# A change to a kernel

A Trainium2 kernel in Tile. Each change is traced through the code before it is run; then its result is given, and at the end why.

## The inputs

From the reference program:

~~~python
kernel_name = 'mk_gnn_resnorm_d1_gnn_r8_c74cbb'
_drawn_inputs = setup_inputs
def setup_inputs(seed: int=0):
    np.random.seed(seed)
    _w = jnp.asarray
    def _rec_inputs():
        import jax
        import jax.numpy as jnp
        _gk = jax.random.key(seed)
        x = -0.0003713 + 1 * jax.random.normal(jax.random.fold_in(_gk, 1), (6250, 256), jnp.float32)
        src = jax.random.randint(jax.random.fold_in(_gk, 2), (100000,), 0, 6250, jnp.int32)
        dst = jnp.minimum((6250 * jax.random.uniform(jax.random.fold_in(_gk, 3), (100000,)) ** 2.0).astype(jnp.int32), 49999)
        _o = jnp.argsort(dst, stable=True)
        src = src[_o]
        dst = dst[_o]
        edge_attr_64 = 0.000189758 + 1.00013 * jax.random.normal(jax.random.fold_in(_gk, 12), (100000, 64), jnp.float32)
        return (x, src, dst, edge_attr_64)
    x, src, dst, edge_attr_64 = _rec_inputs()
    def _L0_gnn_setup():
        import jax, jax.numpy as jnp
        import numpy as np
        N_NODES = 6250
        N_EDGES = 100000
        NODE_IN = 256
        EDGE_OUT = 64
        GLOBAL_IN = 128
        NODE_OUT = 256
        HIDDEN = 512
        N_GRAPHS = 64
        key = jax.random.key(seed)
        ks = jax.random.split(key, 8)
        x = jax.random.normal(ks[0], (N_NODES, NODE_IN), dtype=jnp.float32)
        edge_index = jax.random.randint(ks[1], (2, N_EDGES), 0, N_NODES, dtype=jnp.int64)
        edge_attr = jax.random.normal(ks[2], (N_EDGES, EDGE_OUT), dtype=jnp.float32)
        u = jax.random.normal(ks[3], (N_GRAPHS, GLOBAL_IN), dtype=jnp.float32)
        batch = jnp.sort(jax.random.randint(ks[4], (N_NODES,), 0, N_GRAPHS, dtype=jnp.int64))
        in_dim = NODE_IN + EDGE_OUT + GLOBAL_IN
        b1s = 1.0 / np.sqrt(in_dim)
        b2s = 1.0 / np.sqrt(HIDDEN)
        W1 = jax.random.uniform(ks[5], (in_dim, HIDDEN), dtype=jnp.float32, minval=-b1s, maxval=b1s)
        b1 = jnp.zeros((HIDDEN,), dtype=jnp.float32)
        W2 = jax.random.uniform(ks[6], (HIDDEN, NODE_OUT), dtype=jnp.float32, minval=-b2s, maxval=b2s)
        b2 = jnp.zeros((NODE_OUT,), dtype=jnp.float32)
        return {'x': x, 'edge_index': edge_index, 'edge_attr': edge_attr, 'u': u, 'batch': batch, 'W1': W1, 'b1': b1, 'W2': W2, 'b2': b2}
    _L0_gnn_all = _L0_gnn_setup()
    _L0_gnn_in = {k: v for k, v in _L0_gnn_all.items() if k in ('u', 'W1', 'b1', 'W2', 'b2')}
    del _L0_gnn_all
    return {'x': x, 'src': src, 'dst': dst, 'edge_attr_64': edge_attr_64, 'L0_gnn_u': _L0_gnn_in['u'], 'L0_gnn_W1': _L0_gnn_in['W1'], 'L0_gnn_b1': _L0_gnn_in['b1'], 'L0_gnn_W2': _L0_gnn_in['W2'], 'L0_gnn_b2': _L0_gnn_in['b2']}
def setup_inputs(seed=0):
    import zlib
    import numpy as np
    out = dict(_drawn_inputs(seed))
    spreads = {'L0_gnn_b1': (0.0, 0.1), 'L0_gnn_b2': (0.0, 0.1)}
    factors = {}
    for name, (base, spread) in spreads.items():
        noise = np.random.default_rng([zlib.crc32(name.encode()), seed]).standard_normal(out[name].shape)
        drawn = base * np.exp(spread * noise) if base else spread * noise
        out[name] = jnp.asarray(drawn.astype(out[name].dtype))
    for name, factor in factors.items():
        out[name] = (out[name] * factor).astype(out[name].dtype)
    return out
~~~

## The kernel

This version passes the check below. Parts that the changes do not touch are left out, as marked.

~~~python
from contextlib import ExitStack
import concourse.bass as bass
import concourse.tile as tile
from concourse import mybir
from concourse._compat import with_exitstack
F32 = mybir.dt.float32
BF16 = mybir.dt.bfloat16
I32 = mybir.dt.int32
I16 = mybir.dt.int16
F32R = mybir.dt.float32r
AF = mybir.ActivationFunctionType
# ... lines 12 to 18 stand in the diff
SETS = (3, 3, 3, 4)
# ... lines 20 to 26 stand in the diff
@with_exitstack
def gnn_resnorm_kernel(ctx: ExitStack, tc: tile.TileContext, xt, x, src, edge_attr, u, W1, b1, W2, b2, out):
    nc = tc.nc
    N, D = x.shape
    E, EC = edge_attr.shape
    HID = W1.shape[1]
    GU = u.shape[1]
    KX = D // P
    NH = HID // P
    C = EC + 1
    NT = -(-N // P)
    LAST = N - (NT - 1) * P
    FULL = E // P
    REST = E - FULL * P
    ET = FULL + (REST > 0)
    NBLK = sum(SETS)
    RT = NBLK * BLK
    DT = ET - RT
    ROWS = (P + 1) * NT
    SPARE = ROWS
    TR = -(-(ROWS + P) // P)
    HALF = -(-NT // 2)
    SL = PI * CAP
    NOV = OVC * CAP
    EPS = 1e-5
    assert BP <= P and SL <= P and BLK % T8 == 0 and D <= 512 and GU == P and EC == 64
    assert NT % 2 and NT + OVC <= 2 * PI and NT * CAP + NOV <= 256
    const = ctx.enter_context(tc.tile_pool(name="const", bufs=1))
    dram = ctx.enter_context(tc.tile_pool(name="dram", bufs=1, space=bass.MemoryType.DRAM))
    edge_scope = ctx.enter_context(ExitStack())
# ... lines 57 to 64 stand in the diff
    if REST:
        nc.sync.dma_start(src_d[:REST, DT - 1 :], src[FULL * P :].rearrange("(p o) -> p o", o=1))
    nc.sync.dma_start(src_r, srcr[:, :RT])
    acc = const.tile([P, 2 * HALF, C], F32)
    tables = [dram.tile([TR * P, C], F32, name=f"table{k}") for k in range(NTAB)]
    ZR = next(d for d in range(TR // 3, 0, -1) if TR % d == 0)
    zero = acc.rearrange("p t c -> p (t c)")[:, : ZR * C]
    nc.gpsimd.memset(zero, 0.0)
    def clear(k):
        nc.scalar.dma_start(
            tables[k].rearrange("(p k r) c -> p k (r c)", p=P, r=ZR),
            zero[:, None, :].to_broadcast([P, TR // ZR, ZR * C]),
        )
    ident = const.tile([P, P], F32)
# ... lines 79 to 85 stand in the diff
    )
    nc.vector.tensor_copy(identb, ident)
    CODE = 0x4000
    row_d = const.tile([P, DT], F32)
    away_d = const.tile([P, DT], F32)
    code_d = const.tile([P, DT, 2], I16)
    spare = const.tile([P, 1], F32)
    nc.gpsimd.iota(spare, pattern=[[0, 1]], base=SPARE, channel_multiplier=1, allow_small_or_imprecise_dtypes=True)
# ... lines 94 to 100 stand in the diff
        nc.vector.scalar_tensor_tensor(f, t, 2.0, g, op0=ALU.mult, op1=ALU.add)
    nc.vector.tensor_scalar(ia[:, :DT], src_d, P - 1, None, op0=ALU.bitwise_and)
    nc.vector.tensor_scalar(ib[:, :DT], src_d, 7, None, op0=ALU.arith_shift_right)
    place_of(ib[:, :DT], fa[:, :DT])
    nc.vector.tensor_scalar(row_d, ia[:, :DT], float(NT), float(NT), op0=ALU.mult, op1=ALU.add)
    nc.vector.tensor_add(row_d, row_d, fa[:, :DT])
    nc.vector.tensor_scalar(
        code_d, row_d[:, :, None].to_broadcast([P, DT, 2]), float(CODE), None, op0=ALU.add
    )
    code_db = code_d.rearrange("p t c -> p (t c)").bitcast(BF16).rearrange("p (t c) -> p t c", c=2)
# ... lines 111 to 117 stand in the diff
        nc.sync.dma_start(codes[t0 : t0 + n, :], cs[:n, :])
    nc.vector.tensor_scalar(away_d, row_d, -1.0, spare, op0=ALU.mult, op1=ALU.add)
    for k in range(NTAB):
        clear(k)
    nc.gpsimd.memset(tmp, 1.0)
    nc.gpsimd.affine_select(
        out=tmp, in_=tmp, compare_op=ALU.is_gt, fill=0.0, base=0, pattern=[[1, P]], channel_multiplier=-1
    )
    nc.vector.tensor_copy(before, tmp)
# ... lines 127 to 131 left out
    NB = NT + NT % 2
# ... lines 133 to 136 left out
    powc = const.tile([P, 1], BF16)
# ... lines 138 to 140 left out
    slots = const.tile([P, 2, CAP, PI], BF16)
# ... lines 142 to 153 left out
    slot_iota(slots[:, 1, :, NT - HALF : HALF + OVC // 2], 2 * CAP, 1, NT * CAP)
    iota_n = iota_bf("iota_n", P, 1)
    buck = const.tile([P, RT, 2], BF16)
    tail = const.tile([P, RT, 4], BF16)
    left = const.tile([P, RT], BF16)
    nc.vector.tensor_scalar(ib, src_r, 7, None, op0=ALU.arith_shift_right)
    nc.vector.tensor_copy(buck, ib[:, :, None].to_broadcast([P, RT, 2]))
    nc.vector.tensor_scalar(ia, src_r, P - 1, None, op0=ALU.bitwise_and)
    nc.gpsimd.memset(tail[:, :, 0], 1.0)
# ... lines 163 to 190 stand in the diff
    b2r = const.tile([P, D], F32)
# ... lines 192 to 280 stand in the diff
                bounds_check=ROWS + P - 1,
                oob_is_err=True,
                compute_op=ALU.add,
# ... lines 284 to 319 stand in the diff
        while b >= SETS[i]:
# ... lines 321 to 529 stand in the diff
    eps = const.tile([P, 1], F32)
    nc.vector.memset(eps, EPS)
    MT = 8
    def merge(t0):
        n = min(MT, NT - t0)
        parts = []
        for k, tab in enumerate(tables):
            p = work.tile([P, MT, C], F32, name=f"part{k}", bufs=2)
            nc.sync.dma_start(
                p[:, :n, :], tab[NT:ROWS, :].rearrange("(p t) c -> p t c", p=P)[:, t0 : t0 + n, :]
            )
            parts.append(p)
        for k in range(0, NTAB - 1, 2):
            nc.gpsimd.tensor_add(parts[k][:, :n, :], parts[k][:, :n, :], parts[k + 1][:, :n, :])
# ... lines 544 to 552 stand in the diff
        else:
# ... lines 554 to 564 stand in the diff
        nc.vector.tensor_scalar_max(cnt[:, :nt], tot[:, :nt, EC], 1.0)
        nc.vector.reciprocal(cnt[:, :nt], cnt[:, :nt])
        nc.vector.tensor_mul(mean[:, :nt, :], tot[:, :nt, :EC], cnt[:, :nt, None].to_broadcast([P, nt, EC]))
        mp = work.tile([P, 4, 2, EC], F32R, name="mp")
        nc.scalar.activation(mp[:, :nt, 0, :], mean[:, :nt, :], AF.Copy)
        nc.vector.tensor_sub(mp[:, :nt, 1, :], mean[:, :nt, :], mp[:, :nt, 0, :].bitcast(F32))
        pt = psum.tile([P, 512], F32, name="pt", bufs=1)
        for i in range(nt):
# ... lines 573 to 579 left out
        for h in range(NH):
            ph = psum.tile([P, 512], F32, name="ph", bufs=3)
# ... lines 582 to 585 left out
            hs = hid[:, h, :n]
            nc.vector.tensor_add(hs, ph[:, :n], hs)
            up = hp[:, h, :n]
            if h % 2:
                nc.scalar.activation(hs, hs, AF.Relu)
                nc.scalar.activation(up, hs, AF.Copy)
                nc.gpsimd.tensor_sub(lp[:, h, :n], hs, up.bitcast(F32))
            else:
                nc.scalar.activation(up, hs, AF.Relu)
                nc.vector.scalar_tensor_tensor(
                    lp[:, h, :n], hs, 0.0, up.bitcast(F32), op0=ALU.max, op1=ALU.subtract
                )
# ... lines 598 to 605 stand in the diff
        for i in range(nt):
            po = psum.tile([P, D], F32, name="po", bufs=3)
            passes = [(h, a, b) for h in range(NH) for a, b in ((0, 0), (0, 1), (1, 0))]
            for k, (h, a, b) in enumerate(passes):
                nc.tensor.matmul(
                    po,
                    (lp if a else hp)[:, h, i * P : (i + 1) * P],
                    W2s[:, h, b, :],
# ... lines 614 to 621 left out
        nc.scalar.activation(sd[:, :nt], mv[:, :nt, 1], AF.Sqrt, bias=eps)
        nc.vector.reciprocal(sd[:, :nt], sd[:, :nt])
        shift = work.tile([P, 4], F32, name="shift")
        nc.vector.scalar_tensor_tensor(
            shift[:, :nt], mv[:, :nt, 0], -1.0, sd[:, :nt], op0=ALU.mult, op1=ALU.mult
        )
        for i in range(nt):
# ... lines 629 to 637 stand in the diff
            merge(4 * g + MT)
        node_late(g)
        if g:
            node_out(g - 1)
    node_out(NG - 1)
_INS = ["x", "src", "edge_attr_64", "L0_gnn_u", "L0_gnn_W1", "L0_gnn_b1", "L0_gnn_W2", "L0_gnn_b2"]
_OUTS = [((6250, 256), "float32")]
def kernel(**inputs):
    import numpy as _np
    import concourse.bacc as _bacc
    import concourse.tile as _tile
    from concourse import mybir as _mybir
# ... lines 650 to 656 stand in the diff
        args.append(nc.dram_tensor(f"in_{name}_dram", a.shape, _mybir.dt.from_np(a.dtype), kind="ExternalInput").ap())
    for i, (shape, dtype) in enumerate(_OUTS):
        dt = _mybir.dt.from_np(_np.dtype(dtype))
        args.append(nc.dram_tensor(f"out_{i}_dram", shape, dt, kind="ExternalOutput").ap())
    with _tile.TileContext(nc) as tc:
        gnn_resnorm_kernel(tc, *args)
# ... lines 663 to 665 left out
~~~

## The check

Each version is built for the chip and then run in the instruction-level simulator with its race detector on. The run must end, and the outputs must be finite and agree with the reference within bounds. A version can fail by a data race, a semaphore race, a deadlock, NaN or inf, wrong values, a read of memory that it has not written, or a refusal by the build. The simulator fills memory that was never written with NaN and refuses most reads of bytes that still belong to an earlier tile. Tile gives a tile its slot at its first write; tiles of one tag take their slots in the order in which the code first writes them, while other ready work may be reordered; a deadlock over slots is found when the kernel is built. The race detector takes semaphore waits and drains, with what follows from them, as order. Queue order serves between TensorE's matmuls and transposes, except in the row-tile case below; on another engine it does not order a compute instruction's write after an earlier compute instruction's read, whatever the distance. It also counts as data races, when nothing orders them, two engines on one PSUM bank and 32-partition quadrant, reads included; two matmuls from different row tiles of one tiling mode into one bank and quadrant; and two Pool instructions in which different Q7 cores both read or both write the same 16 partitions, the cores being counted from each operand's start partition. A wait on an engine's compute instruction covers its earlier compute instructions. Most reads of SBUF or PSUM bytes last written under another tensor's name are refused, padding included.

## Change 1, to the kernel above

~~~diff
--- before.py
+++ after.py
@@ -12,7 +12,7 @@
 ALU = mybir.AluOpType
 AX = mybir.AxisListType
 P = 128
-NTAB = 4
+NTAB = 5
 CAP = 3
 BLK = 42
 BP = BLK * CAP
@@ -20,7 +20,7 @@
 PI = 32
 OVG = 6
 OVC = 12
-KEEP = 7
+KEEP = 8
 T8 = 7
 G = 7
 W = 196
@@ -57,8 +57,8 @@
     psum = edge_scope.enter_context(tc.tile_pool(name="psum", bufs=1, space=bass.MemoryType.PSUM))
     work = edge_scope.enter_context(tc.tile_pool(name="edges", bufs=2))
     srcr = src[: FULL * P].rearrange("(p t) -> p t", p=P)
-    src_d = work.tile([P, DT], I32, name="src_d", tag="sums", bufs=4)
-    src_r = work.tile([P, RT], I32, name="src_r", tag="ov", bufs=2)
+    src_d = work.tile([P, DT], I32, name="src_d", tag="sums", bufs=5)
+    src_r = work.tile([P, RT], I32, name="src_r", tag="ov", bufs=1)
     if REST:
         nc.vector.memset(src_d[:, DT - 1 :], N)
     nc.sync.dma_start(src_d[:, : FULL - RT], srcr[:, RT:])
@@ -79,7 +79,7 @@
     identb = const.tile([P, P], BF16)
     before = const.tile([P, P], BF16)
     rankm = const.tile([P, P], BF16)
-    tmp = work.tile([P, P], F32, name="tmp", tag="rest_d")
+    tmp = work.tile([P, P], F32, name="tmp", tag="rest_d", bufs=1)
     nc.gpsimd.memset(ident, 0.0)
     nc.gpsimd.affine_select(
         out=ident, in_=ident, compare_op=ALU.not_equal, fill=1.0, base=0, pattern=[[-1, P]], channel_multiplier=1
@@ -94,7 +94,7 @@
     ia = work.tile([P, RT], I32, name="ia", tag="L", bufs=3)
     ib = work.tile([P, RT], I32, name="ib", tag="L", bufs=3)
     fa = work.tile([P, RT], F32, name="fa", tag="L", bufs=3)
-    fb = work.tile([P, RT], F32, name="fb", tag="ov", bufs=2)
+    fb = work.tile([P, RT], F32, name="fb", tag="xT", bufs=2)
     def place_of(t, f):
         g = fb[:, : t.shape[-1]]
         nc.vector.tensor_scalar(g, t, float(HALF), float(-NT), op0=ALU.is_ge, op1=ALU.mult)
@@ -111,7 +111,7 @@
     codes = dram.tile([DT, P], BF16, name="codes")
     for t0 in range(0, DT, P):
         n = min(P, DT - t0)
-        pc = psum.tile([P, P], BF16, name="pr", tag="pv", bufs=2)
+        pc = psum.tile([P, P], BF16, name="pr", tag="pv", bufs=1)
         nc.tensor.transpose(pc[:n, :], code_db[:, t0 : t0 + n, 0], identb)
         cs = work.tile([P, P], BF16, name="cs", tag="S", bufs=2)
         nc.vector.tensor_copy(cs[:n, :], pc[:n, :])
@@ -163,28 +163,9 @@
     place_of(ib, fa)
     nc.scalar.activation(tail[:, :, 1], fa, AF.Copy)
     nc.scalar.activation(tail[:, :, 2:], ia[:, :, None].to_broadcast([P, RT, 2]), AF.Copy, bias=1.0)
-    attr_r = edge_attr[: FULL * P].rearrange("(p t) c -> p t c", p=P)
-    def load_r(i):
-        a = work.tile([P, T8, EC], F32, name="attr_r", bufs=3)
-        nc.sync.dma_start(a, attr_r[:, i * T8 : (i + 1) * T8, :])
-        return a
-    def load_d(g):
-        t0 = g * G
-        n = min(G, DT - t0)
-        nf = min(n, FULL - RT - t0)
-        a = work.tile([P, G, EC], F32, name="attr_d", bufs=2)
-        c = work.tile([P, G, P], BF16, name="codes_b", bufs=2)
-        if nf < n:
-            nc.vector.memset(a[:, nf:n, :], 0.0)
-        if nf:
-            nc.sync.dma_start(a[:, :nf, :], attr_r[:, RT + t0 : RT + t0 + nf, :])
-        if nf < n:
-            nc.sync.dma_start(a[:REST, nf, :], edge_attr[FULL * P :, :])
-        nc.sync.dma_start(
-            c[:, :n, :],
-            codes[t0 : t0 + n, :].rearrange("(o t) e -> o t e", o=1).to_broadcast([P, n, P]),
-        )
-        return a, c
+    NG = -(-NT // 4)
+    def group(g):
+        return min(4, NT - 4 * g)
     W1x = const.tile([P, KX, HID], F32)
     W1e = const.tile([P, 2, HID], F32R)
     W2s = const.tile([P, NH, 2, D], F32R)
@@ -192,89 +173,95 @@
     hb = const.tile([P, NH], F32)
     hpre = [
         const.tile([P, NH, 4 * P], F32, name=f"hpre{g}") if g < KEEP else dram.tile([P, NH, 4 * P], F32, name=f"hpre{g}")
-        for g in range(-(-NT // 4))
+        for g in range(NG)
     ]
+    raw = {}
     def load_weights():
-        raw = work.tile([P, 2, HID], F32, name="xT", bufs=1)
-        w1e, W1u = raw[:, 0, :], raw[:, 1, :]
-        u0 = work.tile([P, 1], F32, name="u0", bufs=1)
-        b1c = work.tile([P, NH], F32, name="b1c", bufs=1)
-        nc.scalar.dma_start(W1x, W1[:D].rearrange("(k p) h -> p k h", p=P))
+        raw["w1"] = work.tile([P, 2, HID], F32, name="raw_w1", tag="xT", bufs=2)
+        raw["w2"] = work.tile([P, NH, D], F32, name="raw_w2", tag="xT", bufs=2)
+        raw["u0"] = work.tile([P, 1], F32, name="u0", bufs=1)
+        raw["b1"] = work.tile([P, NH], F32, name="b1c", bufs=1)
+        nc.sync.dma_start(W1x, W1[:D].rearrange("(k p) h -> p k h", p=P))
+        nc.sync.dma_start(raw["w1"][:, 1, :], W1[D + EC :])
+        with nc.allow_non_contiguous_dma(reason="a few hundred numbers, once"):
+            nc.sync.dma_start(raw["u0"], u[0].rearrange("(p o) -> p o", o=1))
+            nc.sync.dma_start(raw["b1"], b1.rearrange("(k p) -> p k", p=P))
         for i in range(2):
-            nc.scalar.dma_start(w1e[i * EC : (i + 1) * EC, :], W1[D : D + EC])
-        nc.scalar.activation(W1e[:, 0, :], w1e, AF.Copy)
-        nc.vector.tensor_sub(W1e[:, 1, :], w1e, W1e[:, 0, :].bitcast(F32))
-        nc.scalar.dma_start(W1u, W1[D + EC :])
-        w2 = work.tile([P, NH, D], F32, name="spill", bufs=1)
-        nc.scalar.dma_start(w2, W2.rearrange("(k p) h -> p k h", p=P))
-        nc.scalar.activation(W2s[:, :, 0, :], w2, AF.Copy)
-        nc.vector.tensor_sub(W2s[:, :, 1, :], w2, W2s[:, :, 0, :].bitcast(F32))
-        with nc.allow_non_contiguous_dma(reason="a few hundred numbers, once"):
-            nc.scalar.dma_start(u0, u[0].rearrange("(p o) -> p o", o=1))
-            nc.scalar.dma_start(b1c, b1.rearrange("(k p) -> p k", p=P))
-        nc.scalar.dma_start(b2r, b2.rearrange("(o d) -> o d", o=1).to_broadcast([P, D]))
+            nc.sync.dma_start(raw["w1"][i * EC : (i + 1) * EC, 0, :], W1[D : D + EC])
+        nc.sync.dma_start(raw["w2"], W2.rearrange("(k p) h -> p k h", p=P))
+        nc.sync.dma_start(b2r, b2.rearrange("(o d) -> o d", o=1).to_broadcast([P, D]))
+    def graph_part():
         pu = psum.tile([P, 512], F32, name="ph", bufs=1)
         for h in range(NH):
-            nc.tensor.matmul(pu[:, h : h + 1], W1u[:, h * P : (h + 1) * P], u0, start=True, stop=True)
-        nc.vector.tensor_add(hb, pu[:, :NH], b1c)
-    groups = []
-    order = []
-    for pi in range(HALF):
-        order.append(pi)
-        if pi + HALF < NT:
-            order.append(pi + HALF)
-    NG = -(-NT // 4)
-    groups = [order[4 * g : 4 * g + 4] for g in range(NG)]
-    pos = {t: i for i, t in enumerate(order)}
-    xts = {}
-    spill = {}
+            nc.tensor.matmul(
+                pu[:, h : h + 1], raw["w1"][:, 1, h * P : (h + 1) * P], raw["u0"], start=True, stop=True
+            )
+        nc.vector.tensor_add(hb, pu[:, :NH], raw["b1"])
+    def split_weights():
+        nc.scalar.activation(W1e[:, 0, :], raw["w1"][:, 0, :], AF.Copy)
+        nc.scalar.activation(W2s[:, :, 0, :], raw["w2"], AF.Copy)
+        nc.vector.tensor_sub(W1e[:, 1, :], raw["w1"][:, 0, :], W1e[:, 0, :].bitcast(F32))
+        nc.vector.tensor_sub(W2s[:, :, 1, :], raw["w2"], W2s[:, :, 0, :].bitcast(F32))
+    steps = []
+    def at(t, f, *args):
+        steps.append((t, len(steps), f, args))
+    live = {}
     def node_load(g):
-        xT = work.tile([P, KX, 512], F32, name="xT", bufs=1)
-        for i, t in enumerate(groups[g]):
-            n = P if t < NT - 1 else LAST
-            if n < P:
-                nc.vector.memset(xT[:, :, i * P + n : (i + 1) * P], 0.0)
-            nc.scalar.dma_start(
-                xT[:, :, i * P : i * P + n],
-                xt[:, t * P : t * P + n].rearrange("(k p) n -> p k n", p=P),
-            )
-        xts[g] = xT
-    def node_early(g, h):
-        n = len(groups[g]) * P
-        ph = psum.tile([P, 512], F32, name="ph", bufs=1)
-        for k in range(KX):
-            nc.tensor.matmul(
-                ph[:, :n], W1x[:, k, h * P : (h + 1) * P], xts[g][:, k, :n], start=(k == 0), stop=(k == KX - 1)
-            )
+        n = group(g) * P
+        live["xT", g] = work.tile([P, KX, 512], F32, name="xT", tag="xT", bufs=2)
+        nc.sync.dma_start(
+            live["xT", g][:, :, :n], xt[:, 4 * g * P : 4 * g * P + n].rearrange("(k p) n -> p k n", p=P)
+        )
+    def node_mm(g, h, k):
+        n = group(g) * P
+        if k == 0:
+            live["ph"] = psum.tile([P, 512], F32, name="ph", bufs=1)
+        nc.tensor.matmul(
+            live["ph"][:, :n],
+            W1x[:, k, h * P : (h + 1) * P],
+            live["xT", g][:, k, :n],
+            start=(k == 0),
+            stop=(k == KX - 1),
+        )
+    def node_bias(g, h):
+        n = group(g) * P
         if g < KEEP:
             hs = hpre[g][:, h, :n]
         else:
-            if h == 0:
-                spill[g] = work.tile([P, NH, 512], F32, name="spill", bufs=1)
-            hs = spill[g][:, h, :n]
-        nc.scalar.activation(hs, ph[:, :n], AF.Identity, bias=hb[:, h : h + 1])
-        if g >= KEEP and h == NH - 1:
-            nc.scalar.dma_start(hpre[g][:, :, :n], spill[g][:, :, :n])
+            hs = work.tile([P, 512], F32, name="spill", bufs=2)[:, :n]
+        nc.scalar.activation(hs, live["ph"][:, :n], AF.Identity, bias=hb[:, h : h + 1])
+        if g >= KEEP:
+            nc.sync.dma_start(hpre[g][:, h, :n], hs)
+    attr_r = edge_attr[: FULL * P].rearrange("(p t) c -> p t c", p=P)
     def pairs(ap, n):
         return ap.rearrange("p (a c) -> p a c", c=2)[:, None, :, :].to_broadcast([ap.shape[0], n, ap.shape[-1] // 2, 2])
-    scatters = [0]
-    def scatter(rhs, S, rows, away, n, m=P):
-        ps = psum.tile([P, G, C + 1], F32, name="ps", bufs=1)
+    def high(ap):
+        return ap.rearrange("p t c -> p (t c)").bitcast(BF16).rearrange("p (t c h) -> p t c h", c=EC, h=2)[:, :, :, 1]
+    def sum_mm(key, rhs, n, m):
+        live[key, "ps"] = ps = psum.tile([P, G, C + 1], F32, name="ps", bufs=1)
+        S = live[key, "S"]
         for i in range(n):
             parts = rhs(i)
             for k, (r, w) in enumerate(parts):
                 nc.tensor.matmul(ps[:m, i, w], S[:m, i, :m], r, start=(k == 0), stop=(k == len(parts) - 1))
-        sums = work.tile([P, G, C], F32, name="sums", bufs=4)
-        nc.scalar.activation(sums[:m, :n, :], ps[:m, :n, :C], AF.Copy)
-        move = work.tile([P, G], F32, name="move", bufs=3)
+    def sum_out(key, n, m):
+        live[key, "sums"] = sums = work.tile([P, G, C], F32, name="sums", tag="sums", bufs=5)
+        nc.scalar.activation(sums[:m, :n, :], live[key, "ps"][:m, :n, :C], AF.Copy)
+    def sum_to(key, rows, away, n, m):
+        ps = live.pop((key, "ps"))
+        move = work.tile([P, G], F32, name="move", bufs=2)
         nc.vector.scalar_tensor_tensor(
             move[:m, :n], ps[:m, :n, C], thr[:m], away[:m], op0=ALU.is_ge, op1=ALU.mult
         )
-        to = work.tile([P, G], I32, name="to", bufs=4)
+        live[key, "to"] = to = work.tile([P, G], I32, name="to", bufs=4)
         nc.vector.tensor_add(to[:m, :n], move[:m, :n], rows[:m])
+    scatters = [0]
+    def scatter(key, n, m):
+        sums, to = live.pop((key, "sums")), live.pop((key, "to"))
         for i in range(n):
+            k = scatters[0] % NTAB if scatters[0] >= 8 else scatters[0] % 2
             nc.gpsimd.indirect_dma_start(
-                out=tables[scatters[0] % NTAB],
+                out=tables[k],
                 out_offset=bass.IndirectOffsetOnAxis(ap=to[:m, i : i + 1], axis=0),
                 in_=sums[:m, i, :],
                 in_offset=None,
@@ -284,36 +271,59 @@
             )
             scatters[0] += 1
     lows = []
-    for k in range(3):
+    for k in range(2):
         lo = const.tile([P, G, C + 1], BF16, name=f"low{k}")
         nc.gpsimd.memset(lo[:, :, EC], 1.0)
         nc.gpsimd.tensor_copy(lo[:, :, C : C + 1], powc[:, None, :].to_broadcast([P, G, 1]))
         lows.append(lo)
-    def high(ap):
-        return ap.rearrange("p t c -> p (t c)").bitcast(BF16).rearrange("p (t c h) -> p t c h", c=EC, h=2)[:, :, :, 1]
-    def direct(g, loaded):
-        a, cb = loaded
+    def direct(g, t):
         t0 = g * G
         n = min(G, DT - t0)
-        r = work.tile([P, G, EC], F32, name="rest_d", bufs=2)
-        lo = lows[g % 3]
-        nc.vector.tensor_sub(r[:, :n, :], a[:, :n, :], high(a)[:, :n, :])
-        nc.vector.tensor_sub(lo[:, :n, :EC], r[:, :n, :], high(r)[:, :n, :])
-        S = work.tile([P, G, P], BF16, name="S", bufs=2)
-        nc.vector.tensor_tensor(
-            S[:, :n, :].rearrange("p t (a c) -> p t a c", c=2),
-            cb[:, :n, :].rearrange("p t (a c) -> p t a c", c=2),
-            code_db[:, t0 : t0 + n, None, :].to_broadcast([P, n, P // 2, 2]),
-            op=ALU.is_equal,
-        )
-        ah, rh = high(a), high(r)
-        scatter(
-            lambda i: [(lo[:, i, :], slice(0, C + 1)), (rh[:, i, :], slice(0, EC)), (ah[:, i, :], slice(0, EC))],
-            S,
-            row_d[:, t0 : t0 + n],
-            away_d[:, t0 : t0 + n],
-            n,
-        )
+        lo = lows[g % 2]
+        def load():
+            nf = min(n, FULL - RT - t0)
+            live["a", g] = a = work.tile([P, G, EC], F32, name="attr_d", bufs=2)
+            live["c", g] = c = work.tile([P, G, P], BF16, name="codes_b", bufs=2)
+            if nf < n:
+                nc.vector.memset(a[:, nf:n, :], 0.0)
+            nc.sync.dma_start(
+                c[:, :n, :], codes[t0 : t0 + n, :].rearrange("(o t) e -> o t e", o=1).to_broadcast([P, n, P])
+            )
+            if nf:
+                nc.sync.dma_start(a[:, :nf, :], attr_r[:, RT + t0 : RT + t0 + nf, :])
+            if nf < n:
+                nc.sync.dma_start(a[:REST, nf, :], edge_attr[FULL * P :, :])
+        def rest():
+            a = live["a", g]
+            live["r", g] = r = work.tile([P, G, EC], F32, name="rest_d", tag="rest_d", bufs=1)
+            nc.vector.tensor_sub(r[:, :n, :], a[:, :n, :], high(a)[:, :n, :])
+        def same():
+            live[g, "S"] = S = work.tile([P, G, P], BF16, name="S", tag="S", bufs=2)
+            nc.vector.tensor_tensor(
+                S[:, :n, :].rearrange("p t (a c) -> p t a c", c=2),
+                live["c", g][:, :n, :].rearrange("p t (a c) -> p t a c", c=2),
+                code_db[:, t0 : t0 + n, None, :].to_broadcast([P, n, P // 2, 2]),
+                op=ALU.is_equal,
+            )
+        def low():
+            r = live["r", g]
+            nc.vector.tensor_sub(lo[:, :n, :EC], r[:, :n, :], high(r)[:, :n, :])
+        def mm():
+            ah, rh = high(live["a", g]), high(live["r", g])
+            sum_mm(
+                g,
+                lambda i: [(lo[:, i, :], slice(0, C + 1)), (rh[:, i, :], slice(0, EC)), (ah[:, i, :], slice(0, EC))],
+                n,
+                P,
+            )
+        at(t - 16.0, load)
+        at(t - 11.0, rest)
+        at(t - 10.0, same)
+        at(t - 9.0, low)
+        at(t - 6.0, mm)
+        at(t - 4.0, sum_out, g, n, P)
+        at(t - 2.6, sum_to, g, row_d[:, t0 : t0 + n], away_d[:, t0 : t0 + n], n, P)
+        at(t, scatter, g, n, P)
     sets = [dram.tile([nb, BLK, SL, 2 * W], BF16, name=f"routed{i}") for i, nb in enumerate(SETS)]
     def routed(b):
         i = 0
@@ -321,209 +331,262 @@
             b -= SETS[i]
             i += 1
         return sets[i][b]
-    s2s = {}
-    def rank(b):
+    def rank(b, t, dt):
         t0 = b * BLK
-        rmin = work.tile([P, BLK], F32, name="rmin", bufs=2)
-        for k in range(0, BLK, 2 * T8):
-            oh = work.tile([P, 2 * T8, NB], BF16, name="oh", bufs=2)
+        small = {}
+        def hot(k):
+            if k == 0:
+                live["rmin", b] = work.tile([P, BLK], F32, name="rmin", bufs=2)
+            small["oh"] = oh = work.tile([P, 2 * T8, NB], BF16, name="oh", bufs=2)
             nc.vector.tensor_tensor(
                 oh.rearrange("p t (a c) -> p t a c", c=2),
                 pairs(iota_b, 2 * T8),
                 buck[:, t0 + k : t0 + k + 2 * T8, None, :].to_broadcast([P, 2 * T8, NB // 2, 2]),
                 op=ALU.is_equal,
             )
+        def mm(m):
+            small["pv", m] = pv = psum.tile([P, T8, NB], F32, name="pv", tag="pv", bufs=1)
+            nc.tensor.matmul(pv, rankm, small["oh"][:, m * T8 : (m + 1) * T8, :], start=True, stop=True)
+        def least(k, m):
+            nc.vector.tensor_reduce(
+                live["rmin", b][:, k + m * T8 : k + (m + 1) * T8], small["pv", m], axis=AX.X, op=ALU.min
+            )
+        def over():
+            small["over"] = o = work.tile([P, BLK], BF16, name="over", bufs=2)
+            nc.vector.tensor_scalar(o, live["rmin", b], float(CAP - 100), None, op0=ALU.is_ge)
+            small["sreg"] = s = work.tile([P, BLK], F32, name="sreg", bufs=2)
+            nc.vector.scalar_tensor_tensor(
+                s, live["rmin", b], float(NT), buck[:, t0 : t0 + BLK, 0], op0=ALU.mult, op1=ALU.add
+            )
+        def over_mm():
+            small["pw"] = pw = psum.tile([P, BLK], F32, name="pw", tag="pv", bufs=1)
+            nc.tensor.matmul(pw, before, small["over"], start=True, stop=True)
+        def column():
+            pw, o, sreg = small["pw"], small["over"], small["sreg"]
+            d = work.tile([P, BLK], F32, name="sdiff", bufs=2)
+            nc.vector.tensor_sub(d, pw, sreg)
+            nc.vector.scalar_tensor_tensor(
+                left[:, t0 : t0 + BLK], pw, float(NOV), o, op0=ALU.is_ge, op1=ALU.mult
+            )
+            nc.vector.scalar_tensor_tensor(d, d, float(NT * (CAP - 100)), o, op0=ALU.add, op1=ALU.mult)
+            live["s2", b] = s2 = work.tile([P, BLK, 2], BF16, name="s2", bufs=2)
+            nc.vector.scalar_tensor_tensor(
+                s2,
+                d[:, :, None].to_broadcast([P, BLK, 2]),
+                float(100 * NT),
+                sreg[:, :, None].to_broadcast([P, BLK, 2]),
+                op0=ALU.add,
+                op1=ALU.add,
+            )
+        for q in range(BLK // (2 * T8)):
+            k = 2 * T8 * q
+            v = t + q * dt
+            at(v, hot, k)
             for m in range(2):
-                pv = psum.tile([P, T8, NB], F32, name="pv", bufs=2)
-                nc.tensor.matmul(pv, rankm, oh[:, m * T8 : (m + 1) * T8, :], start=True, stop=True)
-                nc.vector.tensor_reduce(
-                    rmin[:, k + m * T8 : k + (m + 1) * T8], pv, axis=AX.X, op=ALU.min
+                at(v + 1.5 + 3.5 * m, mm, m)
+                at(v + 3.0 + 3.5 * m, least, k, m)
+        v = t + BLK // (2 * T8) * dt
+        at(v, over)
+        at(v + 1.5, over_mm)
+        at(v + 3.0, column)
+    def route(i, t):
+        b, k = divmod(i * T8, BLK)
+        mine = {}
+        def load():
+            mine["a"] = a = work.tile([P, T8, EC], F32, name="attr_r", bufs=3)
+            nc.sync.dma_start(a, attr_r[:, i * T8 : (i + 1) * T8, :])
+        def first():
+            mine["M"] = M = work.tile([P, T8, W], BF16, name="M", bufs=3)
+            nc.scalar.activation(M[:, :, :EC], mine["a"], AF.Copy)
+        def rest():
+            mine["r"] = r = work.tile([P, T8, EC], F32, name="rest_r", bufs=1)
+            nc.vector.tensor_sub(r, mine["a"], mine["M"][:, :, :EC])
+        def second():
+            nc.scalar.activation(mine["M"][:, :, EC : 2 * EC], mine["r"], AF.Copy)
+        def third():
+            M = mine["M"]
+            nc.vector.tensor_sub(M[:, :, 2 * EC : 3 * EC], mine["r"], M[:, :, EC : 2 * EC])
+            nc.vector.tensor_copy(M[:, :, 3 * EC :], tail[:, i * T8 : (i + 1) * T8, :])
+        def hot():
+            mine["O"] = O = work.tile([P, T8, 2 * SL], BF16, name="O", bufs=2)
+            nc.vector.tensor_tensor(
+                O.rearrange("p t (a c) -> p t a c", c=2),
+                pairs(slots.rearrange("p j r s -> p (j r s)"), T8),
+                live["s2", b][:, k : k + T8, None, :].to_broadcast([P, T8, SL, 2]),
+                op=ALU.is_equal,
+            )
+        def mm(q):
+            if q == 0:
+                mine["D"] = work.tile([P, T8, 2, W], BF16, name="D1", bufs=2)
+            mine["pd", q] = pd = psum.tile([P, 2, W], F32, name="pd", bufs=3)
+            for j in range(2):
+                nc.tensor.matmul(
+                    pd[:SL, j, :], mine["O"][:, q, j * SL : (j + 1) * SL], mine["M"][:, q, :], start=True, stop=True
                 )
-        over = work.tile([P, BLK], BF16, name="over", bufs=2)
-        nc.vector.tensor_scalar(over, rmin, float(CAP - 100), None, op0=ALU.is_ge)
-        pw = psum.tile([P, BLK], F32, name="pv", bufs=2)
-        nc.tensor.matmul(pw, before, over, start=True, stop=True)
-        sreg = work.tile([P, BLK], F32, name="sreg", bufs=2)
-        nc.vector.scalar_tensor_tensor(
-            sreg, rmin, float(NT), buck[:, t0 : t0 + BLK, 0], op0=ALU.mult, op1=ALU.add
-        )
-        d = work.tile([P, BLK], F32, name="sdiff", bufs=2)
-        nc.vector.tensor_sub(d, pw, sreg)
-        nc.vector.scalar_tensor_tensor(d, d, float(NT * (CAP - 100)), over, op0=ALU.add, op1=ALU.mult)
-        nc.vector.scalar_tensor_tensor(
-            left[:, t0 : t0 + BLK], pw, float(NOV), over, op0=ALU.is_ge, op1=ALU.mult
-        )
-        s2 = work.tile([P, BLK, 2], BF16, name="s2", bufs=2)
-        nc.vector.scalar_tensor_tensor(
-            s2,
-            d[:, :, None].to_broadcast([P, BLK, 2]),
-            float(100 * NT),
-            sreg[:, :, None].to_broadcast([P, BLK, 2]),
-            op0=ALU.add,
-            op1=ALU.add,
-        )
-        s2s[b] = s2
-    ms = {}
-    def split(i, a):
-        M = work.tile([P, T8, W], BF16, name="M", bufs=3)
-        r = work.tile([P, T8, EC], F32, name="rest_r", bufs=2)
-        nc.scalar.activation(M[:, :, :EC], a, AF.Copy)
-        nc.vector.tensor_sub(r, a, M[:, :, :EC])
-        nc.scalar.activation(M[:, :, EC : 2 * EC], r, AF.Copy)
-        nc.vector.tensor_sub(M[:, :, 2 * EC : 3 * EC], r, M[:, :, EC : 2 * EC])
-        nc.vector.tensor_copy(M[:, :, 3 * EC :], tail[:, i * T8 : (i + 1) * T8, :])
-        ms[i] = M
-    def place(i):
-        b, k = divmod(i * T8, BLK)
-        M = ms.pop(i)
-        O = work.tile([P, T8, 2 * SL], BF16, name="O", bufs=2)
-        nc.vector.tensor_tensor(
-            O.rearrange("p t (a c) -> p t a c", c=2),
-            pairs(slots.rearrange("p j r s -> p (j r s)"), T8),
-            s2s[b][:, k : k + T8, None, :].to_broadcast([P, T8, SL, 2]),
-            op=ALU.is_equal,
-        )
-        D1 = work.tile([P, T8, 2, W], BF16, name="D1", bufs=2)
-        for t in range(T8):
-            pd = psum.tile([P, 2, W], F32, name="pd", bufs=3)
-            for j in range(2):
-                nc.tensor.matmul(pd[:SL, j, :], O[:, t, j * SL : (j + 1) * SL], M[:, t, :], start=True, stop=True)
-            nc.scalar.activation(D1[:SL, t], pd[:SL], AF.Copy)
-        nc.sync.dma_start(
-            routed(b)[k : k + T8].rearrange("t s w -> s t w"), D1[:SL].rearrange("s t j w -> s t (j w)")
-        )
-    ovs = {}
-    def overflow(b):
-        ov = work.tile([P, OVC, W], BF16, name="ov", bufs=2)
-        q = routed(b).rearrange("t (r s) (j w) -> (t r) (s j) w", r=CAP, j=2)
-        nc.sync.dma_start(ov[:BP], q[:, NT : NT + OVC, :])
-        row = work.tile([P, OVC], F32, name="ov_row", bufs=2)
-        nc.vector.scalar_tensor_tensor(
-            row[:BP], ov[:BP, :, 3 * EC + 2], float(NT), ov[:BP, :, 3 * EC + 1], op0=ALU.mult, op1=ALU.add
-        )
-        nc.vector.tensor_copy(
-            ov[:BP, :, 3 * EC + 1 : 3 * EC + 2], powc[:BP, None, :].to_broadcast([BP, OVC, 1])
-        )
-        code = work.tile([P, OVC, 2], I16, name="ov_code", bufs=2)
-        nc.vector.tensor_scalar(
-            code[:BP], row[:BP, :, None].to_broadcast([BP, OVC, 2]), float(CODE), None, op0=ALU.add
-        )
-        cb = code.rearrange("p t c -> p (t c)").bitcast(BF16).rearrange("p (t c) -> p t c", c=2)
-        away = work.tile([P, OVC], F32, name="ov_away", bufs=2)
-        nc.vector.tensor_scalar(away[:BP], row[:BP], -1.0, spare[:BP], op0=ALU.mult, op1=ALU.add)
-        ovs[b] = ov, row, cb, away
-    def overflow_part(b, c0):
-        ov, row, cb, away = ovs[b]
+        def out(q):
+            nc.scalar.activation(mine["D"][:SL, q], mine.pop(("pd", q))[:SL], AF.Copy)
+        def store():
+            nc.sync.dma_start(
+                routed(b)[k : k + T8].rearrange("t s w -> s t w"), mine["D"][:SL].rearrange("s t j w -> s t (j w)")
+            )
+        at(t - 5.5, load)
+        at(t, first)
+        at(t + 2.0, rest)
+        at(t + 3.5, hot)
+        at(t + 4.0, second)
+        at(t + 6.0, third)
+        step = RD / T8
+        for q in range(T8):
+            at(t + 8.0 + q * step, mm, q)
+            at(t + 9.2 + q * step, out, q)
+        at(t + 9.3 + T8 * step, store)
+    def overflow(b, t):
+        def load():
+            live["ov", b] = ov = work.tile([P, OVC, W], BF16, name="ov", tag="ov", bufs=1)
+            q = routed(b).rearrange("t (r s) (j w) -> (t r) (s j) w", r=CAP, j=2)
+            nc.sync.dma_start(ov[:BP], q[:, NT : NT + OVC, :])
+        def head():
+            ov = live["ov", b]
+            live["ov_row", b] = row = work.tile([P, OVC], F32, name="ov_row", bufs=2)
+            nc.vector.scalar_tensor_tensor(
+                row[:BP], ov[:BP, :, 3 * EC + 2], float(NT), ov[:BP, :, 3 * EC + 1], op0=ALU.mult, op1=ALU.add
+            )
+            code = work.tile([P, OVC, 2], I16, name="ov_code", bufs=2)
+            nc.vector.tensor_scalar(
+                code[:BP], row[:BP, :, None].to_broadcast([BP, OVC, 2]), float(CODE), None, op0=ALU.add
+            )
+            live["ov_code", b] = code.rearrange("p t c -> p (t c)").bitcast(BF16).rearrange("p (t c) -> p t c", c=2)
+            nc.vector.tensor_copy(
+                ov[:BP, :, 3 * EC + 1 : 3 * EC + 2], powc[:BP, None, :].to_broadcast([BP, OVC, 1])
+            )
+            live["ov_away", b] = away = work.tile([P, OVC], F32, name="ov_away", bufs=2)
+            nc.vector.tensor_scalar(away[:BP], row[:BP], -1.0, spare[:BP], op0=ALU.mult, op1=ALU.add)
+        at(t, load)
+        at(t + 5.0, head)
+    def overflow_part(b, c0, t):
+        key = ("ov", b, c0)
         n = min(OVG, OVC - c0)
-        pr = psum.tile([P, OVG, P], BF16, name="pv", bufs=2)
-        for i in range(n):
-            nc.tensor.transpose(pr[:, i, :BP], cb[:BP, c0 + i, 0:1].to_broadcast([BP, P]), identb[:BP, :BP])
-        S = work.tile([P, G, P], BF16, name="S", bufs=2)
-        nc.vector.tensor_tensor(
-            S[:BP, :n, :BP].rearrange("p t (a c) -> p t a c", c=2),
-            pr[:BP, :n, :BP].rearrange("p t (a c) -> p t a c", c=2),
-            cb[:BP, c0 : c0 + n, None, :].to_broadcast([BP, n, BP // 2, 2]),
-            op=ALU.is_equal,
-        )
-        scatter(
-            lambda i: [
-                (ov[:BP, c0 + i, 2 * EC : 3 * EC + 2], slice(0, C + 1)),
-                (ov[:BP, c0 + i, EC : 2 * EC], slice(0, EC)),
-                (ov[:BP, c0 + i, :EC], slice(0, EC)),
-            ],
-            S,
-            row[:, c0 : c0 + n],
-            away[:, c0 : c0 + n],
-            n,
-            BP,
-        )
-    def bucket_sums(s, pi):
+        def spread():
+            cb = live["ov_code", b]
+            live[key, "pr"] = pr = psum.tile([P, OVG, P], BF16, name="pr", tag="pr", bufs=1)
+            for i in range(n):
+                nc.tensor.transpose(pr[:, i, :BP], cb[:BP, c0 + i, 0:1].to_broadcast([BP, P]), identb[:BP, :BP])
+        def same():
+            live[key, "S"] = S = work.tile([P, G, P], BF16, name="S", tag="S", bufs=2)
+            nc.vector.tensor_tensor(
+                S[:BP, :n, :BP].rearrange("p t (a c) -> p t a c", c=2),
+                live[key, "pr"][:BP, :n, :BP].rearrange("p t (a c) -> p t a c", c=2),
+                live["ov_code", b][:BP, c0 : c0 + n, None, :].to_broadcast([BP, n, BP // 2, 2]),
+                op=ALU.is_equal,
+            )
+        def mm():
+            ov = live["ov", b]
+            sum_mm(
+                key,
+                lambda i: [
+                    (ov[:BP, c0 + i, 2 * EC : 3 * EC + 2], slice(0, C + 1)),
+                    (ov[:BP, c0 + i, EC : 2 * EC], slice(0, EC)),
+                    (ov[:BP, c0 + i, :EC], slice(0, EC)),
+                ],
+                n,
+                BP,
+            )
+        def to():
+            sum_to(key, live["ov_row", b][:, c0 : c0 + n], live["ov_away", b][:, c0 : c0 + n], n, BP)
+        at(t - 10.0, spread)
+        at(t - 8.0, same)
+        at(t - 6.0, mm)
+        at(t - 4.0, sum_out, key, n, BP)
+        at(t - 2.6, to)
+        at(t, scatter, key, n, BP)
+    def bucket_sums(s, pi, t):
         nb = SETS[s]
         nj = 2 if pi + HALF < NT else 1
-        L = work.tile([P, max(SETS), 2, W], BF16, name="L", bufs=3)
-        nc.sync.dma_start(
-            L[:BP, :nb, :nj].rearrange("q b j w -> q b (j w)"),
-            sets[s].rearrange("b t (r s) w -> s (t r) b w", r=CAP)[pi, :, :, : nj * W],
-        )
-        pa = psum.tile([P, 2, C], F32, name="pa", bufs=1)
-        for j in range(nj):
-            oh = work.tile([P, max(SETS), P], BF16, name="oh2", bufs=2)
+        mine = {}
+        def load():
+            mine["L"] = L = work.tile([P, max(SETS), 2, W], BF16, name="L", tag="L", bufs=3)
+            nc.sync.dma_start(
+                L[:BP, :nb, :nj].rearrange("q b j w -> q b (j w)"),
+                sets[s].rearrange("b t (r s) w -> s (t r) b w", r=CAP)[pi, :, :, : nj * W],
+            )
+        def hot(j):
+            mine["oh", j] = oh = work.tile([P, max(SETS), P], BF16, name="oh2", bufs=4)
             nc.vector.tensor_tensor(
                 oh[:BP, :nb].rearrange("p t (a c) -> p t a c", c=2),
                 pairs(iota_n[:BP], nb),
-                L[:BP, :nb, j, None, 3 * EC + 2 :].to_broadcast([BP, nb, P // 2, 2]),
+                mine["L"][:BP, :nb, j, None, 3 * EC + 2 :].to_broadcast([BP, nb, P // 2, 2]),
                 op=ALU.is_equal,
             )
+        def mm(j):
+            if j == 0:
+                mine["pa"] = psum.tile([P, 2, C], F32, name="pa", bufs=1)
+            L = mine["L"]
             for b in range(nb):
                 for k, (c, w) in enumerate(((2 * EC, C), (EC, EC), (0, EC))):
                     nc.tensor.matmul(
-                        pa[:, j, :w],
-                        oh[:BP, b, :],
+                        mine["pa"][:, j, :w],
+                        mine["oh", j][:BP, b, :],
                         L[:BP, b, j, c : c + w],
                         start=(b == 0 and k == 0),
                         stop=(b == nb - 1 and k == 2),
                     )
-        return pa, nj
-    def early_sums(s, pi):
-        pa, nj = bucket_sums(s, pi)
-        a = acc[:, 2 * pi : 2 * pi + nj, :]
-        if s == 0:
-            nc.scalar.activation(a, pa[:, :nj, :], AF.Copy)
-        else:
-            nc.vector.tensor_add(a, pa[:, :nj, :], a)
+        def out():
+            pa = mine["pa"]
+            a = acc[:, 2 * pi : 2 * pi + nj, :]
+            if s == 0:
+                nc.scalar.activation(a, pa[:, :nj, :], AF.Copy)
+            else:
+                nc.vector.tensor_add(a, pa[:, :nj, :], a)
+        at(t - 4.0, load)
+        for j in range(nj):
+            at(t + 0.4 * j, hot, j)
+            at(t + 1.6 + 0.4 * j, mm, j)
+        at(t + 3.4, out)
     NI = RT // T8
     ND = -(-DT // G)
-    la, ld = {}, {}
-    def do_route(i):
-        b, k = divmod(i * T8, BLK)
-        if i == 0:
-            la[0] = load_r(0)
-            la[1] = load_r(1)
-            rank(0)
-            split(0, la.pop(0))
-        if i + 2 < NI:
-            la[i + 2] = load_r(i + 2)
-        if k == T8 and b + 1 < NBLK:
-            rank(b + 1)
-        if i + 1 < NI:
-            split(i + 1, la.pop(i + 1))
-        place(i)
-    def do_direct(g):
-        if g == 0:
-            ld[0] = load_d(0)
-        if g + 1 < ND:
-            ld[g + 1] = load_d(g + 1)
-        direct(g, ld.pop(g))
-    def do_node(j):
-        g, h = divmod(j, NH)
-        if h == 0:
-            node_load(g)
-        node_early(g, h)
-    R_END = 0.84
-    items = [(i / NI * R_END, do_route, (i,)) for i in range(NI)]
-    pool = [(g / ND, do_direct, (g,), min(G, DT - g * G)) for g in range(ND)]
+    R0 = 14.0
+    RD = 5.5
+    R_END = R0 + NI * RD
+    E_END = R_END + 24.0
+    at(4.0, load_weights)
+    at(24.0, graph_part)
+    at(30.0, split_weights)
     for b in range(NBLK):
-        v = (b + 1) / NBLK * R_END + 0.02
-        items.append((v, overflow, (b,)))
-        parts = range(0, OVC, OVG)
-        for k, c0 in enumerate(parts):
-            pool.append((v + 0.015 + R_END / NBLK * k / len(parts), overflow_part, (b, c0), min(OVG, OVC - c0)))
+        t = R0 + b * BLK // T8 * RD
+        rank(b, t - 5.4 * RD if b else t - 25.0, 1.7 * RD if b else 8.0)
+    for i in range(NI):
+        route(i, R0 + i * RD)
+    pool = [(R0 + g * (E_END - R0) / ND, direct, (g,), min(G, DT - g * G)) for g in range(ND)]
+    for b in range(NBLK):
+        t = R0 + (b + 1) * BLK // T8 * RD + 14.0
+        overflow(b, t)
+        for c0 in range(0, OVC, OVG):
+            pool.append((t + 17.0 + c0 / OVC * BLK // T8 * RD, overflow_part, (b, c0), min(OVG, OVC - c0)))
     pool.sort(key=lambda it: it[0])
-    total = sum(it[3] for it in pool)
-    at = 0
-    for v, f, args, n in pool:
-        items.append((max(at / total * 0.98, v if f is overflow_part else 0), f, args))
-        at += n
-    items += [(0.05, load_weights, ())]
-    items += [(0.08 + 0.9 * j / (NG * NH), do_node, (j,)) for j in range(NG * NH)]
+    v = R0
+    for t, f, args, n in pool:
+        v = max(v, t)
+        f(*args, v)
+        v += n * 1.06
+    n0, n1 = 36.0, E_END
+    for g in range(NG):
+        w = (n1 - n0) / NT * 4
+        at(n0 + g * w - 5.5, node_load, g)
+        for h in range(NH):
+            t = n0 + g * w + h * w / NH
+            at(t, node_mm, g, h, 0)
+            at(t + 2.0, node_mm, g, h, 1)
+            at(t + 4.5, node_bias, g, h)
     nb = 0
     for s_, n_ in enumerate(SETS):
         nb += n_
-        v0 = nb / NBLK * R_END + 0.02
-        v1 = (nb + SETS[s_ + 1]) / NBLK * R_END if s_ + 1 < len(SETS) else 1.0
-        items += [(v0 + (v1 - v0) * pi / HALF, early_sums, (s_, pi)) for pi in range(HALF)]
-    for _, f, args in sorted(items, key=lambda it: it[0]):
-        f(*args)
+        t0 = R0 + nb * BLK // T8 * RD + 22.0
+        t1 = t0 + SETS[s_ + 1] * BLK // T8 * RD if s_ + 1 < len(SETS) else t0 + HALF * 2.4
+        for pi in range(HALF):
+            bucket_sums(s_, pi, t0 + (t1 - t0) * pi / HALF)
+    with tc.manual_schedule(engines={mybir.EngineType.PE, mybir.EngineType.DVE, mybir.EngineType.Activation, mybir.EngineType.Pool}):
+        for _, _, f, args in sorted(steps, key=lambda it: it[:2]):
+            f(*args)
     edge_scope.close()
     work = ctx.enter_context(tc.tile_pool(name="nodes", bufs=2))
     psum = ctx.enter_context(tc.tile_pool(name="psum2", bufs=1, space=bass.MemoryType.PSUM))
@@ -544,9 +607,14 @@
         for p in parts[::2]:
             nc.vector.tensor_add(acc[:, t0 : t0 + n, :], acc[:, t0 : t0 + n, :], p[:, :n, :])
     late = {}
+    def spans(g):
+        nt = group(g)
+        s = [(0, (nt + 1) // 2, 2 * g)]
+        if nt > 1:
+            s.append((1, nt // 2, 2 * g + HALF))
+        return s
     def node_late(g):
-        ts = groups[g]
-        nt = len(ts)
+        nt = group(g)
         n = nt * P
         if g < KEEP:
             hid = hpre[g]
@@ -554,11 +622,15 @@
             hid = work.tile([P, NH, 512], F32, name="hid", bufs=2)
             nc.sync.dma_start(hid[:, :, :n], hpre[g][:, :, :n])
         xb = work.tile([P, 4, D], F32, name="xb", bufs=3)
-        for i, t in enumerate(ts):
-            m = P if t < NT - 1 else LAST
-            if m < P:
-                nc.vector.memset(xb[:, i, :], 0.0)
-            nc.sync.dma_start(xb[:m, i, :], x[t * P : t * P + m, :])
+        for i0, k, t in spans(g):
+            nc.sync.dma_start(
+                xb[:, i0 : i0 + 2 * k - 1 : 2, :], x[t * P : (t + k) * P].rearrange("(t p) d -> p t d", p=P)
+            ) if t + k < NT else None
+            if t + k == NT:
+                if k > 1:
+                    nc.sync.dma_start(xb[:, i0, :], x[t * P : (t + 1) * P])
+                nc.vector.memset(xb[:, i0 + 2 * k - 2, :], 0.0)
+                nc.sync.dma_start(xb[:LAST, i0 + 2 * k - 2, :], x[(NT - 1) * P :])
         mean = work.tile([P, 4, EC], F32, name="mean")
         cnt = work.tile([P, 4], F32, name="cnt")
         tot = acc[:, 4 * g : 4 * g + nt, :]
@@ -598,8 +670,7 @@
         nc.gpsimd.tensor_add(xb[:, :nt, :], xb[:, :nt, :], b2r[:, None, :].to_broadcast([P, nt, D]))
         late[g] = hp, lp, xb
     def node_out(g):
-        ts = groups[g]
-        nt = len(ts)
+        nt = group(g)
         hp, lp, xb = late.pop(g)
         y = work.tile([P, 4, D], F32, name="y")
         mv = work.tile([P, 4, 2], F32, name="mv")
@@ -629,9 +700,15 @@
             nc.scalar.activation(
                 y[:, i, :], y[:, i, :], AF.Identity, bias=shift[:, i : i + 1], scale=sd[:, i : i + 1]
             )
-        for i, t in enumerate(ts):
-            m = P if t < NT - 1 else LAST
-            nc.sync.dma_start(out[t * P : t * P + m, :], y[:m, i, :])
+        for i0, k, t in spans(g):
+            if t + k < NT:
+                nc.sync.dma_start(
+                    out[t * P : (t + k) * P].rearrange("(t p) d -> p t d", p=P), y[:, i0 : i0 + 2 * k - 1 : 2, :]
+                )
+            else:
+                if k > 1:
+                    nc.sync.dma_start(out[t * P : (t + 1) * P], y[:, i0, :])
+                nc.sync.dma_start(out[(NT - 1) * P :], y[:LAST, i0 + 2 * k - 2, :])
     merge(0)
     for g in range(NG):
         if 4 * g % MT == 0 and 4 * g + MT < NT:
@@ -650,7 +727,14 @@
     from concourse.bass_utils import run_bass_kernel_spmd as _run
     nc = _bacc.Bacc("TRN2", target_bir_lowering=False, num_devices=1)
     arrays, args = {}, []
-    feed = [("xt", _np.ascontiguousarray(_np.asarray(inputs["x"]).T))]
+    x = _np.asarray(inputs["x"])
+    nt = -(-x.shape[0] // P)
+    full = _np.zeros((nt * P, x.shape[1]), x.dtype)
+    full[: x.shape[0]] = x
+    half = -(-nt // 2)
+    order = [t for i in range(half) for t in (i, i + half) if t < nt]
+    xt = full.reshape(nt, P, -1)[order].reshape(nt * P, -1).T
+    feed = [("xt", _np.ascontiguousarray(xt))]
     feed += [(name, _np.ascontiguousarray(inputs[name])) for name in _INS]
     for name, a in feed:
         arrays[f"in_{name}_dram"] = a
~~~

### Trace

1. The hunks, in order.
- Constants: NTAB 4→5 and KEEP 7→8, so one more DRAM table and one more SBUF `hpre`.
- Tags: `sums` 4→5, `ov` 2→1, `rest_d` 1, `fb` moved to `xT` (2 slots), `pv` 2→1.
- `load_r`/`load_d` are removed; `load_weights` is split in three and issued from sync.
- Node, sum, direct, rank, route, overflow and bucket code becomes timed steps, sorted and emitted in `tc.manual_schedule` for PE, DVE, Activation and Pool.
- `pr` gets its own PSUM tag; `lows` 3→2, `rest_r` 2→1, `oh2` 2→4, `spill` is per h.
- The node phase uses `group`/`spans`; the host pads and reorders `xt`.

2. Numbers. N=6250 gives NT=49, HALF=25, LAST=106. FULL=781, REST=32, ET=782, NBLK=13, RT=546, DT=236, ND=34 (last n=5), NI=78, NG=13. R_END=14+78·5.5=443, E_END=467.

3. PSUM in the edge scope: `pv` 1, `ph` 1, `ps` 1, `pd` 3, `pr` 1, `pa` 1, which is 8 banks. The largest tiles are `ph` at 2048 bytes, `ps` 7·66·4=1848 and `pd` 1568, so each fits a bank. Eight banks is exactly the chip's supply.

4. SBUF, edge scope. Const: `acc` 13024, eight `hpre` 65536, weights W1x/W1e/W2s 16384, `tail`/`buck`/`left` 7712, `lows` 1856, the rest about 6.1 KB: about 110.6 KB. Edge pool: `sums` 9120, `ov` 4704, `L` 9408, `xT` 8192, `M` 8256, `D1` 11008, `O` 5376, `attr_*` and codes 12544, others about 20.6 KB: about 89.2 KB. It fits.

5. SBUF, node scope. Five `part` tags ×2×2080=20800, `hid` 16384, `xb` 12288, `mean` 2048, `mp` 4096, `y` 8192 and small tiles: about 64,100. With const this is about 174,700 bytes. The allocations of `hp`, `lp` and the transposed means are in lines left out. If `hp` and `lp` are 8192 bytes with two slots and one 2048-byte transposed tile has two, the sum is near 211.7 KB, about 1.1 KB under. The total cannot be formed from the printed lines, so a tight fit stays as a risk.

6. With fixed engine orders, does any tag take a slot before its old tile's last access in step order? Route, period 5.5:
- `attr_r`: load at t−5.5, last read t+2; three later loads at t+11.
- `M`: t to t+12.7; reused at t+16.5.
- `rest_r`, one slot: t+2 to t+6; next t+7.5.
- `O`: t+3.5 to t+12.7; reused t+14.5.
- `D1`: t+9.2 to the store at t+14.8; reused t+20.2.
- `pd`: held 1.2 against a step of 0.786 with three slots.
All are released in time.

7. Rank with one `pv`: mm at v+1.5 and v+5.0, `least` at v+3.0 and v+6.5, next trip at v+9.35 (v+8 for b=0). `over_mm` and `column` follow at +1.5 and +3.0. Block b ends at t+1.35 (t+2 for b=0), the next block starts at t+3.3, and `O` first reads `s2` at t+3.5. The single bank never needs a later reader.

8. Direct and scatter. Entries are at least n·1.06 apart: 7.42, or 6.36 for overflow. `ps`: t−6 to t−2.6, next at t+0.36 or later. `rest_d`: t−11 to t−6, next direct at t−3.58. `attr_d`: t−16 to t−6, two later at t−1.16. `S` (t−10 or t−8, to t−6): two later no earlier than t+2.7. `pr`: t−10 to t−8. `sums`, `to` and `move` have spare slots. The tail group g=33 has n=5, nf=4; its DVE memset at t−16 falls after group 31's last read.

9. Does one `ov` slot close a cycle? With T=R0+33(b+1)+14, load is at T, head at T+5, and the parts are nominally at T+17 and T+33.5; the next load is at T+33 and its head at T+38. The parts slip through `v = max(v, t)`. Directs arrive every 13.32 and cost 7.42; parts arrive every 16.5 and cost 6.36: 94% load. The worst lag, a part just behind a direct, is about 7.4. So the second part's mm is at most near T+34.9 and its `same` near T+32.9. The next load may be emitted before that mm, but it is a sync DMA; its DVE reader at T+38 comes after. PE work before T+34.9 uses loads issued at least 5.5 earlier, so sync waiting for the slot blocks nothing that mm needs. No cycle forms.

10. Does the overflow load come after the stores it reads? The block's last store is at R0+33(b+1)−5.5+14.8, which is +9.3, and the load is at +14. Bucket loads come at +18. Both follow the writer, so tracking orders them.

11. Buckets, tightest spacing 2.4: `L` from t−4 to t+2.0, three later at t+3.2; `pa` from t+1.6 to t+3.4, next t+4.0; `oh2` has four slots for two per step. The j=0 group stops before j=1 starts in `pa`, so a later start flag clears no open sum.

12. Nodes: w=35.2 and 8.8 per h; `ph` is held t to t+4.5. `graph_part` at 24 closes `pu`, and `hb` is written before 40.5. `xT`: `fb`, `raw_w1`, `raw_w2`, then the first load at 30.5, after `split_weights` at 30.0. Both halves of `raw_w1` slot 0 are written by the two 64-row DMAs. `spill` stores every h of groups 8 to 12 over the same `:n` that `hid` reads.

13. Indices: position 4g+i maps to tiles 2g, 2g+25, 2g+1, 2g+26; `spans` writes xb 0,2 and 1,3. For g=11 the second span is tiles 47 and 48: 48 is zeroed and 106 rows loaded. For g=12 only tile 24. The host order is the same interleave, padded to 6272 columns. Merge with five tables adds 0+1 and 2+3, then `parts[::2]` takes 0, 2, 4: each counted once.

14. The fifth table: `clear(k)` runs for all NTAB, ZR=17 divides TR=51, and every scatter goes through the tile `tables[k]`, which carries the tracked order of accumulating DMAs. Name closures hold: keys in `live` differ per group, and `ps` is popped only after `sum_out`.

15. Weighing: no cycle, race or unwritten byte was found. The riskiest new access is the one-slot `ov` reload, closed by `at(t + 5.0, head)` falling after the previous part's mm. What remains is the node-phase space and unseen behaviour of the fixed order. The forecast is a pass; a build refusal for space, then a deadlock, would be the likeliest failures.

Verdict before the run: it passes the check (chance of passing: 79 in 100).

### Result

The version passed the check.

## Why change 1 passed

A near version read memory that it had not written, or went out of bounds:

~~~text
RuntimeError: Attempt to read data for sbuf tensor rmin_200 (id: 54) accessed memory that's partially uninitialized
~~~

From that version to this one (the hunks that bear on the fault; 16 others are left out):

~~~diff
--- before.py
+++ after.py
@@ -381,12 +383,11 @@
             v = t + q * dt
             at(v, hot, k)
-            at(v + 0.8, mm, 0)
-            at(v + 0.9, mm, 1)
-            at(v + 1.6, least, k, 0)
-            at(v + 2.0, least, k, 1)
+            for m in range(2):
+                at(v + 1.5 + 3.5 * m, mm, m)
+                at(v + 3.0 + 3.5 * m, least, k, m)
         v = t + BLK // (2 * T8) * dt
         at(v, over)
-        at(v + 0.7, over_mm)
-        at(v + 1.3, column)
+        at(v + 1.5, over_mm)
+        at(v + 3.0, column)
     def route(i, t):
         b, k = divmod(i * T8, BLK)
@@ -552,13 +554,13 @@
     for b in range(NBLK):
         t = R0 + b * BLK // T8 * RD
-        rank(b, t - 5.6 * RD if b else t - 6.0, 1.7 * RD if b else 1.2)
+        rank(b, t - 5.4 * RD if b else t - 25.0, 1.7 * RD if b else 8.0)
     for i in range(NI):
         route(i, R0 + i * RD)
     pool = [(R0 + g * (E_END - R0) / ND, direct, (g,), min(G, DT - g * G)) for g in range(ND)]
     for b in range(NBLK):
-        t = R0 + (b + 1) * BLK // T8 * RD + 9.0
+        t = R0 + (b + 1) * BLK // T8 * RD + 14.0
         overflow(b, t)
         for c0 in range(0, OVC, OVG):
-            pool.append((t + 11.0 + c0 / OVC * BLK // T8 * RD, overflow_part, (b, c0), min(OVG, OVC - c0)))
+            pool.append((t + 17.0 + c0 / OVC * BLK // T8 * RD, overflow_part, (b, c0), min(OVG, OVC - c0)))
     pool.sort(key=lambda it: it[0])
     v = R0
~~~

The near version broke in block 0's rank, where step times alone set program order. `over` reads all of `rmin`, so every `least` must be emitted earlier. The driver line `rank(b, t - 5.4 * RD if b else t - 25.0, 1.7 * RD if b else 8.0)` keeps this right. With three trips and dt 8.0, the last `least` comes 16+3.0+3.5=22.5 after the start and `over` at 24. For later blocks, dt is 9.35: 25.2 against 28.05.

The near version gave block 0 a dt of 1.2, with `at(v + 1.6, least, k, 0)` and `at(v + 2.0, least, k, 1)`. Its last trip's reduces came at 4.0 and 4.4, but `over` at 3.6. So `over` was emitted with the last 14 of the 42 `rmin` columns unwritten, which fits "partially uninitialized" on `rmin_200`. The message names only the tensor; in the printed code `over` is the only step that reads `rmin`. Later near blocks were safe: 20.7 against 28.05.

The deciding rule comes from the code, which emits `sorted(steps, ...)`, and from the message: a tile's read sees only writes emitted before it.

On a chip. No chip run of this version is shown, and a pass in the simulator leaves that open.

The trace in hindsight. No single step decided it; steps 6 to 12 closed the order tag by tag. Steps 8 and 14 hold false details that did no harm. Step 8 leaves out the gap after group 33, which has n=5: the next entry, block 11's second overflow part (nominally 457.5), comes only 5.3 later. Its `ps` therefore starts at t−0.7, not at "t+0.36 or later", which is still after t−2.6. Step 14 says that the keys in `live` differ per group, but `live["ph"]` is one key for all groups; it holds because each use ends by t+4.5 and the next begins at t+8.8. Step 7 came nearest: it lists `least` up to v+6.5 and the next trip at v+8 for block 0, but asks only about the `pv` bank, the next block and the reader of `s2`. It never compares the last `least` (22.5) with `over` (24), the margin the near version lost. Step 15 named the `ov` reload as riskiest; nothing shown bears that out. Step 5 rested on left-out allocations, and its 211.7 KB on guessed slot counts; its own terms add to about 211.6 KB, some 1.2 KB under. The result settles its space doubt and step 9's cycle doubt for the build. Step 9's lag of 7.4 is argued, not simulated.

To carry over. When steps are emitted by hand-set times, compare the last trip's latest writer with the whole-tile reader after the loop, separately for each special-cased spacing such as the first block's.
